# A change to a kernel

A Trainium2 kernel in raw Bass. Each change is traced through the code before it is run; then its result is given, and at the end why.

## The inputs

The reference program's inputs, by name, type and shape:

~~~text
x: float32 [1250, 768]
src: int32 [20000]
dst: int32 [20000]
edge_type_3: int32 [20000]
L0_gnn_W: float32 [768, 768]
L0_gnn_b: float32 [768]
L1_gnn_W1: float32 [3, 768, 768]
L1_gnn_q1: float32 [768, 4]
L1_gnn_k1: float32 [768, 4]
L1_gnn_b1: float32 [768]
L1_gnn_W2: float32 [3, 768, 768]
L1_gnn_q2: float32 [768, 1]
L1_gnn_k2: float32 [768, 1]
L1_gnn_b2: float32 [768]
~~~

## The kernel

This version passes the check below. Parts that the changes do not touch are left out, as marked.

~~~python
from contextlib import ExitStack
import concourse.bass as bass
from concourse import mybir
ALU = mybir.AluOpType
ACT = mybir.ActivationFunctionType
AX = mybir.AxisListType
F32 = mybir.dt.float32
BF16 = mybir.dt.bfloat16
F16 = mybir.dt.float16
I32 = mybir.dt.int32
ds = bass.ds
P = 128
N = 1250
E = 20000
D = 768
R = 3
NT = (N + P - 1) // P
NP_ = NT * P
KT = D // P
LAST = N - (NT - 1) * P
EP, EC = 125, 160
assert EP * EC == E
PAIR = 2 * P
MAXPAIRS = (E + NT * (PAIR - 1)) // PAIR
PAIRS_STEP = 3
NPAIR = R * NT * PAIRS_STEP
assert NPAIR >= MAXPAIRS + 2
T = 2 * NPAIR
HALF = D // 2
RING = 3
ROW = D + 4
ROUND = 12582912.0
NEG = -1.5e38
EPS_LN = 1e-5
EPS_Z = 1e-16
SLOPE = 0.2
def gnn_kernel(nc, x, src, dst, edge_type, W0, b0, W1, q1, k1, b1, W2, q2, k2, b2, out, debug=None):
    HEADS = {1: 4, 2: 1}
# ... lines 39 to 42 left out
    WIDTH = {0: D + 1, 1: D + HEADS[1], 2: D + HEADS[2]}
    rows = {l: nc.dram_tensor(f"rows{l}", [NP_ if l == 0 else R * NP_, WIDTH[l]], F32).ap() for l in (0, 1, 2)}
    keys = {l: nc.dram_tensor(f"keys{l}", [R * NP_, HEADS[l]], F32).ap() for l in (1, 2)}
    with ExitStack() as ctx:
        def sb(name, shape, dt=F32):
            return ctx.enter_context(nc.sbuf_tensor(name, shape, dt))
        def sem(name):
            return ctx.enter_context(nc.semaphore(name))
        ps = ctx.enter_context(nc.psum_tensor("ps", [P, 8, 512], F32))
        psf = ps[:, :, :].rearrange("p b c -> p (b c)")
        xs = sb("xs", [P, NT, D])
        hT = sb("hT", [P, KT, NP_])
        wreg = sb("wreg", [P, 2, KT, D])
        hw0 = wreg[:, :, :, :].rearrange("p a k d -> p (a k d)")[:, 0:NT * D].rearrange("p (t d) -> p t d", t=NT)
        stT = sb("stT", [P, T * P], BF16)
# ... lines 58 to 62 left out
        zw = sb("zw", [P, 2, 2, 4, P])
        negm = hn[:, 0, 0:4 * P].rearrange("p (a b c) -> p a b c", a=2, b=2)
        s16 = sb("s16", [P, 2, P], BF16)
        bias = sb("bias", [P, D])
        etmp = sb("etmp", [P, D])
        mtm = etmp[:, 0:NPAIR * 4]
        qv = etmp[:, NPAIR * 4:NPAIR * 4 + NT * 2 * R * 4].rearrange("p (t q) -> p t q", t=NT)
        stf = stT[:, :].bitcast(F32)
        at = [0]
        def temp(words, dt=F32, parts=P):
            v = stf[0:parts, at[0]:at[0] + words]
            at[0] += words
            assert at[0] <= T * P // 2
            return v if dt == F32 else v.bitcast(dt)
# ... lines 77 to 93 left out
        PB = 4
# ... lines 95 to 98 left out
        iota_f = sb("iota_f", [P, T])
        iota_h = sb("iota_h", [P, T], F16)
        iota_p = sb("iota_p", [P, 1])
        ident = sb("ident", [P, P])
        ident16 = sb("ident16", [P, P], BF16)
        zero16 = sb("zero16", [P, HALF + 2], BF16)
# ... lines 105 to 107 left out
        al = sb("al", [P, T * 4])
        fields = al[:, 0:2 * T].rearrange("p (f c) -> p f c", f=2)
        t_r = al[:, 2 * T:3 * T]
        t_s = al[:, 3 * T:4 * T]
        tl = sb("tl", [P, T])
        idx0 = sb("idx0", [P, T], I32)
        idxr = sb("idxr", [P, T], I32)
        idxs = sb("idxs", [P, 2 * RING], I32)
        kidx = sb("kidx", [P, 2, 2 * PAIRS_STEP], I32)
        rmask = sb("rmask", [P, T, R])
        pj = sb("pj", [P, NT, NPAIR])
        tot = sb("tot", [P, NT])
        cnt = sb("cnt", [P, NT])
        pstart = sb("pstart", [P, 2, NT + 6])
# ... lines 122 to 130 left out
        q16 = sb("q16", [P, NT, 3, R * 4], BF16)
        m16 = sb("m16", [P, NT, 3, 4], BF16)
        mx = sb("mx", [P, NT, 4])
        mxr = sb("mxr", [P, NT, 4])
        kb = sb("kb", [P, 2, 2 * PAIRS_STEP, 4])
        qs = sb("qs", [P, T * 4])
        me = qs
        atmp = sb("atmp", [P, 2 * PAIRS_STEP * 4])
        mt = sb("mt", [P, NPAIR * 4])
        z = sb("z", [P, 4])
        rz = sb("rz", [P, 4])
        qe = ringf[:, 0:T * R * 4]
# ... lines 143 to 149 left out
        pool_c = sem("pool_c")
# ... lines 151 to 157 left out
        slots_ready = sem("slots_ready")
# ... lines 159 to 161 left out
        p_ready = sem("p_ready")
# ... lines 163 to 170 left out
        turn = sem("turn")
# ... lines 172 to 175 left out
        s_w = {l: sem(f"s_w{l}") for l in (1, 2)}
        s_wb = {l: [sem(f"s_wb{l}_{i}") for i in range(2)] for l in (1, 2)}
        stage_in = {l: sem(f"stage_in{l}") for l in (1, 2)}
# ... lines 179 to 182 left out
        qe_done = {l: sem(f"qe_done{l}") for l in (1, 2)}
        qe_read = {l: sem(f"qe_read{l}") for l in (1, 2)}
        qs_ready = sem("qs_ready")
        k_in = {l: [sem(f"k_in{l}_{i}") for i in range(2)] for l in (1, 2)}
        k_used = {l: sem(f"k_used{l}") for l in (1, 2)}
        k_ix = sem("k_ix")
        al_step = {l: sem(f"al_step{l}") for l in (1, 2)}
        nm_step = {l: sem(f"nm_step{l}") for l in (1, 2)}
        z_in = {l: sem(f"z_in{l}") for l in (1, 2)}
        z_done = {l: sem(f"z_done{l}") for l in (1, 2)}
        z_read = {l: sem(f"z_read{l}") for l in (1, 2)}
        m16_ready = sem("m16_ready")
        me_done = {l: sem(f"me_done{l}") for l in (1, 2)}
        me_read = {l: sem(f"me_read{l}") for l in (1, 2)}
# ... lines 197 to 202 left out
        NW = 2 * R * KT
        tbank = [2 * (n % 2) for n in range(NW + NT)] + [4 + 2 * (n % 2) for n in range(2 * NT)]
        def tbuf(n):
            return psf[:, tbank[n] * 512:tbank[n] * 512 + D]
        def load_bounds(eng):
            eng.wait_ge(bounds_ready, 1)
            return [0] + [eng.value_load(bounds[0:1, j:j + 1], min_val=j, max_val=MAXPAIRS) for j in range(1, NT + 1)]
# ... lines 210 to 242 left out
            def relay(l):
                sp.sem_inc(g_in[l], 1)
                with sp.Fori(0, groups) as g:
                    for s in range(2 * RING):
                        sp.wait_ge(g_sem[l][s], 16 * (g + 1))
                        sp.sem_inc(g_in[l], 1)
            relay(0)
            def load_weights(l, r):
                sp.dma_start(wreg[:, r % 2, :, :], Wd[l][r].rearrange("(k p) n -> p k n", p=P)).then_inc(s_wb[l][r % 2], 16)
# ... lines 252 to 294 left out
        def _(pool):
            nc.gpsimd.iota(iota_f[:, :], [[1, T]], base=0, channel_multiplier=0, allow_small_or_imprecise_dtypes=True).then_inc(pool_c, 1)
            nc.gpsimd.iota(iota_h[:, :], [[1, T]], base=0, channel_multiplier=0, allow_small_or_imprecise_dtypes=True).then_inc(pool_c, 1)
            nc.gpsimd.iota(iota_p[:, :], [[0, 1]], base=0, channel_multiplier=1, allow_small_or_imprecise_dtypes=True).then_inc(pool_c, 1)
            nc.gpsimd.memset(half[:, :], -0.5).then_inc(pool_c, 1)
            nc.gpsimd.memset(zero16[:, :], 0.0).then_inc(pool_c, 1)
            nc.gpsimd.memset(ones[:, :], 1.0).then_inc(pool_c, 1)
            pool.wait_ge(pool_c, 6)
            pool.wait_ge(var_ready, 1)
            nc.gpsimd.tensor_tensor(rstd[:, :], vare[:, :], half[:, :], ALU.pow).then_inc(rstd_ready, 1)
            pool.wait_ge(deg_ready, 1)
            nc.gpsimd.tensor_tensor(dinv[:, :], deg[:, :], half[:, :], ALU.pow).then_inc(dinv_ready, 1)
            bnd = load_bounds(pool)
            groups = (bnd[NT] + (RING - 1)) // RING
            def gather_rows(l, idx, ix0):
                with pool.Fori(0, groups) as g:
                    pool.wait_ge(g_in[l], 2 * RING * g + 1)
                    nc.gpsimd.tensor_copy(idxs[:, :], idx[:, ds(g * (2 * RING), 2 * RING)]).then_inc(ix, 1)
                    pool.wait_ge(ix, g + (ix0 + 1))
                    pool.sem_inc(turn, 1)
                    for s in range(2 * RING):
                        if s % 2 == 0:
                            pool.wait_ge(w_used[l], g * (2 * RING) + (s + 2))
                            pool.sem_inc(turn, 1)
                        nc.gpsimd.indirect_dma_start(ring[:, s, 0:WIDTH[l]], None, rows[l], bass.IndirectOffsetOnAxis(idxs[:, s:s + 1], 0)).then_inc(g_sem[l][s], 16)
            pool.wait_ge(slots_ready, 1)
            pool.wait_ge(s_rows0, 16 * (NT + 1))
            gather_rows(0, idx0, 0)
            pool.wait_ge(var_ready, 2)
            nc.gpsimd.tensor_tensor(rstd[:, :], vare[:, :], half[:, :], ALU.pow).then_inc(rstd_ready, 1)
            ix_count = groups
            for l in (1, 2):
                pool.wait_ge(s_keys, 16 * R * l)
                pool.sem_inc(k_used[l], 2)
                with pool.Fori(0, R * NT // 2) as g:
                    for hf in range(2):
                        pool.wait_ge(k_used[l], 2 * g + (hf + 1))
                        nc.gpsimd.tensor_copy(kidx[:, hf, :], idxr[:, ds((2 * g + hf) * (2 * PAIRS_STEP), 2 * PAIRS_STEP)]).then_inc(k_ix, 1)
                        pool.wait_ge(k_ix, 2 * g + (hf + 1 + (l - 1) * R * NT))
                        pool.sem_inc(turn, 1)
                        for s in range(2 * PAIRS_STEP):
                            nc.gpsimd.indirect_dma_start(kb[:, hf, s, 0:HEADS[l]], None, keys[l], bass.IndirectOffsetOnAxis(kidx[:, hf, s:s + 1], 0)).then_inc(k_in[l][hf], 16)
                for hf in range(2):
                    pool.wait_ge(stage_out[l][hf], 16 * R * NT // 2)
                pool.wait_ge(rows_go[l], 1)
                gather_rows(l, idxr, ix_count)
                ix_count = ix_count + groups
        @block.scalar
        def _(act):
            def copy_t(n, out_ap, func=ACT.Copy):
                act.wait_ge(t_ready, n + 1)
                return nc.scalar.activation(out_ap, tbuf(n), func)
# ... lines 347 to 350 left out
            for l in (1, 2):
                act.wait_ge(wt_used, l * R * KT)
                nc.scalar.activation(wqk[l][:, :, :, :],
                                     ps[:, 3 + l, 0:KT * 2 * R * HEADS[l]].rearrange("p (k a q) -> p k a q", k=KT, a=2), ACT.Copy).then_inc(wq_copied, 1)
# ... lines 355 to 368 left out
            for l in (1, 2):
                H = HEADS[l]
# ... lines 371 to 389 left out
                if l == 1:
                    for j in range(NT):
                        act.wait_ge(elu_in, j + 1)
                        nc.scalar.activation(etmp[:, :], etmp[:, :], ACT.Exp).then_inc(elu_exp, 1)
                        if j >= 1:
                            copy_t(NW + 2 * NT + j - 1, hT[:, :, (j - 1) * P:j * P]).then_inc(t_free, 1)
                    copy_t(NW + 3 * NT - 1, hT[:, :, (NT - 1) * P:NT * P]).then_inc(t_free, 1)
        @block.vector
        def _(dve):
            chain = [0]
            def link(ins):
                chain[0] += 1
                ins.then_inc(dve_c, 1)
                dve.wait_ge(dve_c, chain[0])
            V = nc.vector
            V.memset(xs[96:P, NT - 1, :], 0.0).then_inc(xpad, 1)
            dve.wait_ge(pool_c, 6)
            V.tensor_scalar(ident[:, :], iota_f[:, 0:P], iota_p[:, 0:1], None, ALU.is_equal).then_inc(consts, 1)
            V.tensor_scalar(ident16[:, :], iota_f[:, 0:P], iota_p[:, 0:1], None, ALU.is_equal).then_inc(consts, 1)
            V.tensor_scalar(upper[:, :], iota_f[0:EP, 0:P], iota_p[0:EP, 0:1], None, ALU.is_gt).then_inc(consts, 1)
            V.memset(stage[:, :, :], 1.0).then_inc(consts, 1)
            dve.wait_ge(s_edges, 48)
# ... lines 412 to 436 left out
            while s < NT:
                V.tensor_copy(pstart[:, 1 - u, 1:s + 1], pstart[:, u, 1:s + 1])
                link(V.tensor_tensor(pstart[:, 1 - u, s + 1:NT + 1], pstart[:, u, s + 1:NT + 1], pstart[:, u, 1:NT + 1 - s], ALU.add))
                u, s = 1 - u, 2 * s
            V.tensor_copy(bounds[:, :], pstart[:, u, 0:NT + 1]).then_inc(bounds_ready, 1)
            link(V.scalar_tensor_tensor(base[:, :], pstart[:, u, 0:NT], float(PAIR), ps[:, 7, 0:NT], ALU.mult, ALU.add))
            link(V.tensor_scalar(base[:, :], base[:, :], -1.0, None, ALU.add))
# ... lines 444 to 448 left out
            link(V.tensor_scalar(slot_hi, t_b, -ROUND, None, ALU.add))
            link(V.scalar_tensor_tensor(slot_lo, slot_hi, -float(P), t_a, ALU.mult, ALU.add))
            dve.wait_ge(ranks_out, 1)
            for j in range(NT):
                link(V.tensor_scalar(pj[:, j, :], iota_f[:, 0:NPAIR], pstart[:, u, j:j + 1], NEG, ALU.is_lt, ALU.mult))
                link(V.tensor_scalar(mtm[:, 0:NPAIR], iota_f[:, 0:NPAIR], pstart[:, u, j + 1:j + 2], NEG, ALU.is_ge, ALU.mult))
                link(V.tensor_tensor(pj[:, j, :], pj[:, j, :], mtm[:, 0:NPAIR], ALU.add))
            def moments(j):
                V.bn_stats(stats[:, 0, :], xs[:, j, 0:HALF])
                link(V.bn_stats(stats[:, 1, :], xs[:, j, HALF:D]))
                link(V.bn_aggr(mv[:, j, :], stats[:, :, :].rearrange("p a c -> p (a c)")))
# ... lines 460 to 466 left out
            dve.wait_ge(rstd_ready, 1)
            def edge_columns(c0):
                for b in range(PB):
                    dve.wait_ge(perm_free, c0 + (b + 1))
                    V.tensor_scalar(oh_lo[:, b, :], iota_h[0:EP, 0:P], slot_lo[:, ds(c0 + b, 1)], None, ALU.is_equal)
                    V.tensor_scalar(oh_tg[:, b, :], iota_h[0:EP, 0:P], dloc[:, ds(c0 + b, 1)], None, ALU.is_equal)
                    V.tensor_scalar(oh_hi[:, b, 0, :], iota_h[0:EP, :], slot_hi[:, ds(c0 + b, 1)], field1[:, ds(c0 + b, 1)], ALU.is_equal, ALU.mult)
                    V.tensor_scalar(oh_hi[:, b, 1, :], iota_h[0:EP, :], slot_hi[:, ds(c0 + b, 1)], field2[:, ds(c0 + b, 1)], ALU.is_equal, ALU.mult).then_inc(perm_in, 1)
# ... lines 475 to 490 left out
            for r in range(R):
                V.tensor_scalar(rmask[:, :, r], t_r[:, :], float(r), None, ALU.is_equal)
            link(V.scalar_tensor_tensor(t_s[:, :], t_r[:, :], float(NP_), t_s[:, :], ALU.mult, ALU.add))
            V.tensor_copy(idxr[:, :], t_s[:, :]).then_inc(slots_ready, 1)
            dve.wait_ge(slots_ready, 1)
            bnd = load_bounds(dve)
            groups = (bnd[NT] + (RING - 1)) // RING
            def finish0(j):
                dve.wait_ge(w_used[0], 2 * bnd[j + 1] + 2 * RING)
                if j == 0:
                    dve.wait_ge(dinv_ready, 1)
                    dve.wait_ge(s_bias[0], 16)
                bk = 2 * (j % 2)
                link(V.scalar_tensor_tensor(etmp[:, :].rearrange("p (a c) -> p a c", a=2), hw0[:, j, :].rearrange("p (a c) -> p a c", a=2), dinv[:, j:j + 1], ps[:, bk:bk + 2, 0:HALF], ALU.mult, ALU.add))
                dve.sem_inc(acc_free[0], 1)
                link(V.scalar_tensor_tensor(xs[:, j, :], etmp[:, :], dinv[:, j:j + 1], xs[:, j, :], ALU.mult, ALU.add))
                V.tensor_tensor(xs[:, j, :], xs[:, j, :], bias[:, :], ALU.add).then_inc(x1_ready, 1)
                dve.wait_ge(x1_ready, j + 1)
                moments(j)
            for j in range(NT):
                with dve.Fori(bnd[j], bnd[j + 1]) as i:
                    for b in range(2):
                        t = 2 * i + b
                        if b == 0:
                            dve.wait_ge(st_ready, i + 1)
                        V.tensor_scalar(s16[:, b, :], iota_h[:, 0:P], tl[:, ds(t, 1)], None, ALU.is_equal).then_inc(o16_in, 1)
                        dve.wait_ge(g_in[0], t + 2)
                        dve.wait_ge(w_used[0], t + (2 * RING - 1))
                        V.tensor_scalar(zw[:, 0, b, 0, :], iota_f[:, 0:P], tl[:, ds(t, 1)], ring[:, ds((i % RING) * 2 + b, 1), D:D + 1].rearrange("p a c -> p (a c)"), ALU.is_equal, ALU.mult).then_inc(w_in[0], 1)
                if j >= 1:
                    finish0(j - 1)
            finish0(NT - 1)
            V.tensor_scalar(vare[:, :], mv[:, :, 1], EPS_LN, None, ALU.add).then_inc(var_ready, 1)
            for l in (1, 2):
                H = HEADS[l]
                if l == 1:
                    dve.wait_ge(rstd_ready, 2)
                    for j in range(NT):
                        dve.wait_ge(t_ready, NW + NT + j - 1)
                        V.tensor_scalar(hn[:, j % 2, :], xs[:, j, :], mv[:, j, 0:1], rstd[:, j:j + 1], ALU.subtract, ALU.mult).then_inc(hn_ready, 1)
                if l == 2:
                    dve.wait_ge(s_keys, 16 * R)
# ... lines 533 to 541 left out
                        link(V.tensor_tensor(qv[:, :, 0:R * H], qv[:, :, 0:R * H], q16[:, :, part, 0:R * H], ALU.subtract))
                dve.sem_inc(q16_ready, 1)
                dve.wait_ge(g_in[l - 1], 2 * RING * groups + 1)
                link(V.memset(qe[:, 0:T * R * H], 0.0))
                with dve.Fori(0, bnd[NT]) as i:
                    dve.wait_ge(qe_done[l], i + 1)
                    V.tensor_reduce(qe[:, ds(i * (2 * R * H), 2 * R * H)].rearrange("p (b q) -> p b q", b=2),
                                    ps[:, ds(i % 2 + 2, 1), 0:2 * 3 * R * H].rearrange("p o (b c q) -> p (o b) q c", b=2, c=3), AX.X, ALU.add).then_inc(qe_read[l], 1)
                dve.wait_ge(qe_read[l], bnd[NT] + 2)
                qe3 = qe[:, 0:T * R * H].rearrange("p (t h) -> p t h", h=H)
                link(V.tensor_tensor(qe3, qe3, rmask[:, :, :].rearrange("p t r -> p (t r)").unsqueeze(2).to_broadcast([P, T * R, H]), ALU.mult))
                V.tensor_reduce(qs[:, 0:T * H].rearrange("p (t h) -> p t h", h=H), qe[:, 0:T * R * H].rearrange("p (t r h) -> p t h r", r=R, h=H), AX.X, ALU.add).then_inc(rows_go[l], 1)
                dve.wait_ge(rows_go[l], 1)
                dve.sem_inc(z_in[l], 1)
                def maxima(r, n):
                    bk = 4 + 2 * (n % 2)
                    dve.wait_ge(z_done[l], r * (NT * PAIRS_STEP) + (n + 1))
                    V.tensor_reduce(mt[:, ds(r * (NT * PAIRS_STEP * H) + n * H, H)],
                                    psf[:, bk * 512:bk * 512 + 2 * H * P].rearrange("p (b h e) -> p h b e", b=2, h=H), AX.XY, ALU.max).then_inc(z_read[l], 1)
                with dve.Fori(0, R) as r:
                    for nt in range(NT):
                        hf = nt % 2
                        C = 2 * PAIRS_STEP
                        at_ = r * (NT * C * H) + nt * C * H
                        dve.wait_ge(k_in[l][hf], r * (16 * C * NT // 2) + 16 * C * (nt // 2 + 1))
                        V.tensor_tensor(atmp[:, 0:C * H].rearrange("p (c h) -> p c h", h=H), qs[:, ds(at_, C * H)].rearrange("p (c h) -> p c h", h=H), kb[:, hf, :, 0:H], ALU.add).then_inc(k_used[l], 1)
                        dve.wait_ge(k_used[l], r * NT + (nt + 3))
                        V.scalar_tensor_tensor(al[:, ds(at_, C * H)], atmp[:, 0:C * H], SLOPE, atmp[:, 0:C * H], ALU.mult, ALU.max).then_inc(al_step[l], 1)
                        dve.wait_ge(al_step[l], r * NT + (nt + 1))
                        for k in range(PAIRS_STEP):
                            n = nt * PAIRS_STEP + k
                            dve.wait_ge(z_in[l], r * (NT * PAIRS_STEP) + max(n, 1))
                            for b in range(2):
                                tt = r * (NT * C) + (nt * C + 2 * k + b)
                                V.tensor_scalar(negm[:, n % 2, b, :], iota_f[:, 0:P], tl[:, ds(tt, 1)], NEG, ALU.not_equal, ALU.mult).then_inc(nm_step[l], 1)
                            for b in range(2):
                                tt = r * (NT * C) + (nt * C + 2 * k + b)
                                dve.wait_ge(nm_step[l], r * (2 * NT * PAIRS_STEP) + (2 * n + b + 1))
                                for h in range(H):
                                    last = V.tensor_scalar(zw[:, n % 2, b, h, :], negm[:, n % 2, b, :], al[:, ds(tt * H + h, 1)], None, ALU.add)
                            last.then_inc(z_in[l], 1)
                            if n >= 1:
                                maxima(r, n - 1)
                    maxima(r, NT * PAIRS_STEP - 1)
                dve.wait_ge(z_read[l], NPAIR + 2)
                for j in range(NT):
                    m3 = mtm[:, 0:NPAIR * H].rearrange("p (h i) -> p h i", h=H)
                    link(V.tensor_tensor(m3, mt[:, 0:NPAIR * H].rearrange("p (i h) -> p h i", h=H), pj[:, j, :].unsqueeze(1).to_broadcast([P, H, NPAIR]), ALU.add))
                    link(V.tensor_reduce(mx[:, j, 0:H], m3, AX.X, ALU.max))
                link(V.tensor_copy(mxr[:, :, 0:H], mx[:, :, 0:H]))
                for part in range(3):
                    link(V.tensor_copy(m16[:, :, part, 0:H], mxr[:, :, 0:H]))
                    if part < 2:
                        link(V.tensor_tensor(mxr[:, :, 0:H], mxr[:, :, 0:H], m16[:, :, part, 0:H], ALU.subtract))
                link(V.memset(me[:, 0:T * H], 0.0))
                dve.sem_inc(m16_ready, 1)
                with dve.Fori(0, bnd[NT]) as i:
                    dve.wait_ge(me_done[l], i + 1)
                    V.tensor_reduce(me[:, ds(i * (2 * H), 2 * H)].rearrange("p (b q) -> p b q", b=2),
                                    ps[:, ds(i % 2, 1), 0:2 * 3 * H].rearrange("p o (b c q) -> p (o b) q c", b=2, c=3), AX.X, ALU.add).then_inc(me_read[l], 1)
                dve.wait_ge(me_read[l], bnd[NT] + 2)
                link(V.tensor_tensor(me[:, 0:T * H], al[:, 0:T * H], me[:, 0:T * H], ALU.subtract))
                V.tensor_scalar(me[:, 0:T * H], me[:, 0:T * H], 0.0, None, ALU.min).then_inc(al_ready, 1)
                dve.wait_ge(e_ready, l)
                def finish(j):
                    dve.wait_ge(w_used[l], 2 * bnd[j + 1] + 2 * RING)
                    if j == 0:
                        dve.wait_ge(s_bias[l], 16)
                    bk = 2 * (j % 2)
                    W = HALF // 2 + 1
# ... lines 612 to 644 left out
        def _(pe):
            mm = nc.tensor.matmul
            def transposes(n, tile):
                for k in range(KT):
                    last = nc.tensor.transpose(tbuf(n)[:, k * P:(k + 1) * P], tile(k), ident[:, :])
                last.then_inc(t_ready, 1)
# ... lines 651 to 653 left out
            def wq_tile(n):
                l, r, k = tiles[n]
                H = HEADS[l]
                pe.wait_ge(t_free, n + 1)
                o = ps[:, 3 + l, 0:KT * 2 * R * H].rearrange("p (k a r h) -> p k a r h", k=KT, a=2, r=R)[:, k, :, r, :]
                for f in range(KT):
                    last = mm(o, wt[n % 2][:, f * P:(f + 1) * P], qk[l][:, f, :, :], start=(f == 0), stop=(f == KT - 1))
                last.then_inc(wt_used, 1)
# ... lines 662 to 676 left out
            for nt in range(NT):
# ... lines 678 to 687 left out
                with pe.Fori(nt * (EC // NT // PB), (nt + 1) * (EC // NT // PB)) as g:
                    c = PB * g
                    for b in range(PB):
                        pe.wait_ge(perm_in, c + (b + 1))
                        mm(ps[:, 6, 0:2 * T], oh_lo[:, b, :], oh_hi[:, b, :, :].rearrange("p f c -> p (f c)"), start=False, stop=False, skip_group_check=True)
                        mm(ps[:, 7, 0:NT], oh_tg[:, b, :], bucket[:, :, ds(c + b, 1)].rearrange("p j c -> p (j c)"), start=False, stop=False, skip_group_check=True).then_inc(perm_free, 1)
                pe.wait_ge(t_free, n + 1)
                for h in range(2):
                    if nt >= 1:
                        pe.wait_ge(hw_ready, 2 * (nt - 1) + h + 1)
                    for k in range(KT):
                        last = mm(ps[:, 4 + h, 0:HALF], hT[:, k, nt * P:(nt + 1) * P], w0s[:, k, h * HALF:(h + 1) * HALF], start=(k == 0), stop=(k == KT - 1))
                    last.then_inc(p_ready, 1)
            bnd = load_bounds(pe)
            def open_acc(l, j):
                if j >= 2:
                    pe.wait_ge(acc_free[l], j - 1)
                for a in range(2):
                    mm(ps[:, 2 * (j % 2) + a, 0:HALF + 2], zero16[:, 0:P], zero16[:, :], start=True, stop=False, skip_group_check=True)
            pe.sem_inc(w_used[0], 2 * RING)
            pe.sem_inc(st_copied, 2)
            pe.sem_inc(st_ready, 1)
            for j in range(NT):
# ... lines 711 to 722 left out
            for l in (1, 2):
                H = HEADS[l]
                if l == 1:
                    pe.wait_ge(st_copied, bnd[NT] + 2)
                    for nt in range(NT):
                        n = NW + NT + nt
# ... lines 729 to 737 left out
                        last = mm(ps[:, 0, nt * 2 * R * H:(nt + 1) * 2 * R * H], hT[:, k, nt * P:(nt + 1) * P], wqk[l][:, k, :, :].rearrange("p a q -> p (a q)"), start=(k == 0), stop=(k == KT - 1))
                last.then_inc(qv_done, 1)
                pe.wait_ge(q16_ready, l)
                pe.sem_inc(qe_read[l], 2)
                for j in range(NT):
                    with pe.Fori(bnd[j], bnd[j + 1]) as i:
                        pe.wait_ge(qe_read[l], i + 1)
                        for b in range(2):
                            last = mm(ps[:, ds(i % 2 + 2, 1), b * 3 * R * H:(b + 1) * 3 * R * H].rearrange("p o (c q) -> p (o c) q", c=3), stT[:, ds((2 * i + b) * P, P)], q16[:, j, :, 0:R * H], start=True, stop=True)
                        last.then_inc(qe_done[l], 1)
                pe.wait_ge(qe_read[l], bnd[NT] + 2)
                pe.sem_inc(z_read[l], 2)
                pe.sem_inc(stage_in[l], 4)
                with pe.Fori(0, R) as r:
                    for nt in range(NT):
                        if nt == 0:
                            pe.wait_ge(s_w[l], r + 1)
                        for h in range(2):
                            pe.wait_ge(stage_in[l], r * (2 * NT) + (2 * nt + h + 1))
                            for k in range(KT):
                                last = mm(ps[:, 2 * (nt % 2) + h, 0:HALF], hT[:, k, nt * P:(nt + 1) * P], wreg[:, ds(r % 2, 1), k, h * HALF:(h + 1) * HALF].rearrange("p o c -> p (o c)"), start=(k == 0), stop=(k == KT - 1))
                            last.then_inc(p_ready, 1)
                        for k in range(PAIRS_STEP):
                            n = nt * PAIRS_STEP + k
                            pe.wait_ge(z_in[l], r * (NT * PAIRS_STEP) + (n + 2))
                            pe.wait_ge(z_read[l], r * (NT * PAIRS_STEP) + (n + 1))
                            bk = 4 + 2 * (n % 2)
                            for b in range(2):
                                for h in range(H):
                                    c = bk * 512 + (b * H + h) * P
                                    last = nc.tensor.transpose(psf[:, c:c + P], zw[:, n % 2, b, h, :], ident[:, :])
                            last.then_inc(z_done[l], 1)
                pe.wait_ge(m16_ready, l)
                pe.wait_ge(stage_in[l], 4 + 2 * R * NT)
                pe.sem_inc(me_read[l], 2)
                for j in range(NT):
                    with pe.Fori(bnd[j], bnd[j + 1]) as i:
                        pe.wait_ge(me_read[l], i + 1)
                        for b in range(2):
                            last = mm(ps[:, ds(i % 2, 1), b * 3 * H:(b + 1) * 3 * H].rearrange("p o (c q) -> p (o c) q", c=3), stT[:, ds((2 * i + b) * P, P)], m16[:, j, :, 0:H], start=True, stop=True)
                        last.then_inc(me_done[l], 1)
                pe.wait_ge(me_read[l], bnd[NT] + 2)
                pe.sem_inc(w_used[l], 2 * RING)
                for j in range(NT + 1):
                    if j < NT:
                        open_acc(l, j)
                        with pe.Fori(bnd[j], bnd[j + 1]) as i:
                            for b in range(2):
# ... lines 786 to 788 left out
                                W = HALF // 2 + 1
# ... lines 790 to 804 left out
_INS = ['x', 'src', 'dst', 'edge_type_3', 'L0_gnn_W', 'L0_gnn_b', 'L1_gnn_W1', 'L1_gnn_q1', 'L1_gnn_k1', 'L1_gnn_b1',
        'L1_gnn_W2', 'L1_gnn_q2', 'L1_gnn_k2', 'L1_gnn_b2']
def kernel(**inputs):
# ... lines 808 to 813 left out
    for name in _INS:
        a = _np.ascontiguousarray(inputs[name])
        arrays[f"in_{name}"] = a
        args.append(nc.dram_tensor(f"in_{name}", a.shape, _mybir.dt.from_np(a.dtype), kind="ExternalInput").ap())
    out = nc.dram_tensor("out_x", (N, D), F32, kind="ExternalOutput").ap()
# ... lines 819 to 822 left out
~~~

## The check

Each version is built for the chip and then run in the instruction-level simulator with its race detector on. The run must end, and the outputs must be finite and agree with the reference within bounds. A version can fail by a data race, a semaphore race, a deadlock, NaN or inf, wrong values, a read of memory that it has not written, or a refusal by the build. The simulator fills memory that was never written with NaN and refuses most reads of bytes that still belong to an earlier tile.

## Change 1, to the kernel above

~~~diff
--- before.py
+++ after.py
@@ -24,6 +24,13 @@
 MAXPAIRS = (E + NT * (PAIR - 1)) // PAIR
 PAIRS_STEP = 3
 NPAIR = R * NT * PAIRS_STEP
+KB = 2 * PAIRS_STEP
+SPREAD = 6
+SPREAD_W = 64
+MAX_AT = (1, 3, 5, 7, 8, 9)
+MAX_STEPS = (R - 1) * len(MAX_AT)
+assert MAX_STEPS >= NT and len(MAX_AT) % 2 == 0
+assert NPAIR % SPREAD == 0
 assert NPAIR >= MAXPAIRS + 2
 T = 2 * NPAIR
 HALF = D // 2
@@ -65,8 +72,7 @@
         s16 = sb("s16", [P, 2, P], BF16)
         bias = sb("bias", [P, D])
         etmp = sb("etmp", [P, D])
-        mtm = etmp[:, 0:NPAIR * 4]
-        qv = etmp[:, NPAIR * 4:NPAIR * 4 + NT * 2 * R * 4].rearrange("p (t q) -> p t q", t=NT)
+        qv = etmp[:, 0:NT * 2 * R * 4].rearrange("p (t q) -> p t q", t=NT)
         stf = stT[:, :].bitcast(F32)
         at = [0]
         def temp(words, dt=F32, parts=P):
@@ -111,11 +117,10 @@
         t_s = al[:, 3 * T:4 * T]
         tl = sb("tl", [P, T])
         idx0 = sb("idx0", [P, T], I32)
-        idxr = sb("idxr", [P, T], I32)
+        idxr = sb("idxr", [P, T + KB], I32)
         idxs = sb("idxs", [P, 2 * RING], I32)
         kidx = sb("kidx", [P, 2, 2 * PAIRS_STEP], I32)
         rmask = sb("rmask", [P, T, R])
-        pj = sb("pj", [P, NT, NPAIR])
         tot = sb("tot", [P, NT])
         cnt = sb("cnt", [P, NT])
         pstart = sb("pstart", [P, 2, NT + 6])
@@ -135,8 +140,9 @@
         kb = sb("kb", [P, 2, 2 * PAIRS_STEP, 4])
         qs = sb("qs", [P, T * 4])
         me = qs
-        atmp = sb("atmp", [P, 2 * PAIRS_STEP * 4])
-        mt = sb("mt", [P, NPAIR * 4])
+        atmp = sb("atmp", [P, KB * 4])
+        btmp = sb("btmp", [P, KB * 4])
+        ctmp = sb("ctmp", [P, KB * 4])
         z = sb("z", [P, 4])
         rz = sb("rz", [P, 4])
         qe = ringf[:, 0:T * R * 4]
@@ -188,6 +194,8 @@
         k_ix = sem("k_ix")
         al_step = {l: sem(f"al_step{l}") for l in (1, 2)}
         nm_step = {l: sem(f"nm_step{l}") for l in (1, 2)}
+        b_used = {l: sem(f"b_used{l}") for l in (1, 2)}
+        m_chain = {l: sem(f"m_chain{l}") for l in (1, 2)}
         z_in = {l: sem(f"z_in{l}") for l in (1, 2)}
         z_done = {l: sem(f"z_done{l}") for l in (1, 2)}
         z_read = {l: sem(f"z_read{l}") for l in (1, 2)}
@@ -299,7 +307,8 @@
             nc.gpsimd.memset(half[:, :], -0.5).then_inc(pool_c, 1)
             nc.gpsimd.memset(zero16[:, :], 0.0).then_inc(pool_c, 1)
             nc.gpsimd.memset(ones[:, :], 1.0).then_inc(pool_c, 1)
-            pool.wait_ge(pool_c, 6)
+            nc.gpsimd.memset(idxr[:, T:T + KB], 0).then_inc(pool_c, 1)
+            pool.wait_ge(pool_c, 7)
             pool.wait_ge(var_ready, 1)
             nc.gpsimd.tensor_tensor(rstd[:, :], vare[:, :], half[:, :], ALU.pow).then_inc(rstd_ready, 1)
             pool.wait_ge(deg_ready, 1)
@@ -323,17 +332,36 @@
             pool.wait_ge(var_ready, 2)
             nc.gpsimd.tensor_tensor(rstd[:, :], vare[:, :], half[:, :], ALU.pow).then_inc(rstd_ready, 1)
             ix_count = groups
+            kix_count = 0
             for l in (1, 2):
+                H = HEADS[l]
+                batches2 = (bnd[NT] + (2 * PAIRS_STEP - 1)) // (2 * PAIRS_STEP)
+                def ask_keys(hf, batch, n):
+                    nc.gpsimd.tensor_copy(kidx[:, hf, :], idxr[:, ds(batch * KB, KB)]).then_inc(k_ix, 1)
+                    pool.wait_ge(k_ix, n)
+                    pool.sem_inc(turn, 1)
+                    for s in range(KB):
+                        nc.gpsimd.indirect_dma_start(kb[:, hf, s, 0:H], None, keys[l], bass.IndirectOffsetOnAxis(kidx[:, hf, s:s + 1], 0)).then_inc(k_in[l][hf], 16)
+                def score(hf, g):
+                    batch = 2 * g + hf
+                    pool.wait_ge(k_in[l][hf], 16 * KB * g + 16 * KB)
+                    nc.gpsimd.tensor_tensor(atmp[:, 0:KB * H].rearrange("p (c h) -> p c h", h=H), qs[:, ds(batch * (KB * H), KB * H)].rearrange("p (c h) -> p c h", h=H), kb[:, hf, :, 0:H], ALU.add).then_inc(k_used[l], 1)
+                    pool.wait_ge(k_used[l], batch + 1)
+                    nc.gpsimd.tensor_scalar(btmp[:, 0:KB * H], atmp[:, 0:KB * H], 0.0, SLOPE, ALU.min, ALU.mult).then_inc(b_used[l], 1)
+                    nc.gpsimd.tensor_scalar(ctmp[:, 0:KB * H], atmp[:, 0:KB * H], 0.0, None, ALU.max).then_inc(b_used[l], 1)
+                    pool.wait_ge(b_used[l], 2 * batch + 2)
+                    nc.gpsimd.tensor_tensor(al[:, ds(batch * (KB * H), KB * H)], btmp[:, 0:KB * H], ctmp[:, 0:KB * H], ALU.add).then_inc(al_step[l], PAIRS_STEP)
+                    pool.wait_ge(al_step[l], PAIRS_STEP * batch + PAIRS_STEP)
                 pool.wait_ge(s_keys, 16 * R * l)
-                pool.sem_inc(k_used[l], 2)
-                with pool.Fori(0, R * NT // 2) as g:
-                    for hf in range(2):
-                        pool.wait_ge(k_used[l], 2 * g + (hf + 1))
-                        nc.gpsimd.tensor_copy(kidx[:, hf, :], idxr[:, ds((2 * g + hf) * (2 * PAIRS_STEP), 2 * PAIRS_STEP)]).then_inc(k_ix, 1)
-                        pool.wait_ge(k_ix, 2 * g + (hf + 1 + (l - 1) * R * NT))
-                        pool.sem_inc(turn, 1)
-                        for s in range(2 * PAIRS_STEP):
-                            nc.gpsimd.indirect_dma_start(kb[:, hf, s, 0:HEADS[l]], None, keys[l], bass.IndirectOffsetOnAxis(kidx[:, hf, s:s + 1], 0)).then_inc(k_in[l][hf], 16)
+                ask_keys(0, 0, kix_count + 1)
+                pool.wait_ge(qs_ready, l)
+                with pool.Fori(0, batches2) as g:
+                    ask_keys(1, 2 * g + 1, kix_count + (2 * g + 2))
+                    score(0, g)
+                    ask_keys(0, 2 * g + 2, kix_count + (2 * g + 3))
+                    score(1, g)
+                pool.wait_ge(k_in[l][0], 16 * KB * batches2 + 16 * KB)
+                kix_count = kix_count + (2 * batches2 + 1)
                 for hf in range(2):
                     pool.wait_ge(stage_out[l][hf], 16 * R * NT // 2)
                 pool.wait_ge(rows_go[l], 1)
@@ -403,7 +431,7 @@
                 dve.wait_ge(dve_c, chain[0])
             V = nc.vector
             V.memset(xs[96:P, NT - 1, :], 0.0).then_inc(xpad, 1)
-            dve.wait_ge(pool_c, 6)
+            dve.wait_ge(pool_c, 7)
             V.tensor_scalar(ident[:, :], iota_f[:, 0:P], iota_p[:, 0:1], None, ALU.is_equal).then_inc(consts, 1)
             V.tensor_scalar(ident16[:, :], iota_f[:, 0:P], iota_p[:, 0:1], None, ALU.is_equal).then_inc(consts, 1)
             V.tensor_scalar(upper[:, :], iota_f[0:EP, 0:P], iota_p[0:EP, 0:1], None, ALU.is_gt).then_inc(consts, 1)
@@ -449,10 +477,6 @@
             link(V.tensor_scalar(slot_hi, t_b, -ROUND, None, ALU.add))
             link(V.scalar_tensor_tensor(slot_lo, slot_hi, -float(P), t_a, ALU.mult, ALU.add))
             dve.wait_ge(ranks_out, 1)
-            for j in range(NT):
-                link(V.tensor_scalar(pj[:, j, :], iota_f[:, 0:NPAIR], pstart[:, u, j:j + 1], NEG, ALU.is_lt, ALU.mult))
-                link(V.tensor_scalar(mtm[:, 0:NPAIR], iota_f[:, 0:NPAIR], pstart[:, u, j + 1:j + 2], NEG, ALU.is_ge, ALU.mult))
-                link(V.tensor_tensor(pj[:, j, :], pj[:, j, :], mtm[:, 0:NPAIR], ALU.add))
             def moments(j):
                 V.bn_stats(stats[:, 0, :], xs[:, j, 0:HALF])
                 link(V.bn_stats(stats[:, 1, :], xs[:, j, HALF:D]))
@@ -491,10 +515,11 @@
             for r in range(R):
                 V.tensor_scalar(rmask[:, :, r], t_r[:, :], float(r), None, ALU.is_equal)
             link(V.scalar_tensor_tensor(t_s[:, :], t_r[:, :], float(NP_), t_s[:, :], ALU.mult, ALU.add))
-            V.tensor_copy(idxr[:, :], t_s[:, :]).then_inc(slots_ready, 1)
+            V.tensor_copy(idxr[:, 0:T], t_s[:, :]).then_inc(slots_ready, 1)
             dve.wait_ge(slots_ready, 1)
             bnd = load_bounds(dve)
             groups = (bnd[NT] + (RING - 1)) // RING
+            batches2 = (bnd[NT] + (2 * PAIRS_STEP - 1)) // (2 * PAIRS_STEP)
             def finish0(j):
                 dve.wait_ge(w_used[0], 2 * bnd[j + 1] + 2 * RING)
                 if j == 0:
@@ -521,6 +546,13 @@
                     finish0(j - 1)
             finish0(NT - 1)
             V.tensor_scalar(vare[:, :], mv[:, :, 1], EPS_LN, None, ALU.add).then_inc(var_ready, 1)
+            def gather_spread(l, out_, width, done, read):
+                n = 2 * SPREAD
+                with dve.Fori(0, NPAIR // SPREAD) as g:
+                    dve.wait_ge(done, SPREAD * g + SPREAD)
+                    V.tensor_reduce(out_[:, ds(g * (n * width), n * width)].rearrange("p (t q) -> p t q", t=n),
+                                    psf[:, ds((g % 2) * (n * SPREAD_W) + 5 * 512, n * SPREAD_W)].rearrange("p (t x) -> p t x", t=n)[:, :, 0:3 * width].rearrange("p t (c q) -> p t q c", c=3), AX.X, ALU.add).then_inc(read, SPREAD)
+                dve.wait_ge(read, NPAIR + 2 * SPREAD)
             for l in (1, 2):
                 H = HEADS[l]
                 if l == 1:
@@ -542,64 +574,49 @@
                         link(V.tensor_tensor(qv[:, :, 0:R * H], qv[:, :, 0:R * H], q16[:, :, part, 0:R * H], ALU.subtract))
                 dve.sem_inc(q16_ready, 1)
                 dve.wait_ge(g_in[l - 1], 2 * RING * groups + 1)
-                link(V.memset(qe[:, 0:T * R * H], 0.0))
-                with dve.Fori(0, bnd[NT]) as i:
-                    dve.wait_ge(qe_done[l], i + 1)
-                    V.tensor_reduce(qe[:, ds(i * (2 * R * H), 2 * R * H)].rearrange("p (b q) -> p b q", b=2),
-                                    ps[:, ds(i % 2 + 2, 1), 0:2 * 3 * R * H].rearrange("p o (b c q) -> p (o b) q c", b=2, c=3), AX.X, ALU.add).then_inc(qe_read[l], 1)
-                dve.wait_ge(qe_read[l], bnd[NT] + 2)
+                gather_spread(l, qe, R * H, qe_done[l], qe_read[l])
                 qe3 = qe[:, 0:T * R * H].rearrange("p (t h) -> p t h", h=H)
                 link(V.tensor_tensor(qe3, qe3, rmask[:, :, :].rearrange("p t r -> p (t r)").unsqueeze(2).to_broadcast([P, T * R, H]), ALU.mult))
                 V.tensor_reduce(qs[:, 0:T * H].rearrange("p (t h) -> p t h", h=H), qe[:, 0:T * R * H].rearrange("p (t r h) -> p t h r", r=R, h=H), AX.X, ALU.add).then_inc(rows_go[l], 1)
                 dve.wait_ge(rows_go[l], 1)
-                dve.sem_inc(z_in[l], 1)
-                def maxima(r, n):
-                    bk = 4 + 2 * (n % 2)
-                    dve.wait_ge(z_done[l], r * (NT * PAIRS_STEP) + (n + 1))
-                    V.tensor_reduce(mt[:, ds(r * (NT * PAIRS_STEP * H) + n * H, H)],
-                                    psf[:, bk * 512:bk * 512 + 2 * H * P].rearrange("p (b h e) -> p h b e", b=2, h=H), AX.XY, ALU.max).then_inc(z_read[l], 1)
-                with dve.Fori(0, R) as r:
-                    for nt in range(NT):
-                        hf = nt % 2
-                        C = 2 * PAIRS_STEP
-                        at_ = r * (NT * C * H) + nt * C * H
-                        dve.wait_ge(k_in[l][hf], r * (16 * C * NT // 2) + 16 * C * (nt // 2 + 1))
-                        V.tensor_tensor(atmp[:, 0:C * H].rearrange("p (c h) -> p c h", h=H), qs[:, ds(at_, C * H)].rearrange("p (c h) -> p c h", h=H), kb[:, hf, :, 0:H], ALU.add).then_inc(k_used[l], 1)
-                        dve.wait_ge(k_used[l], r * NT + (nt + 3))
-                        V.scalar_tensor_tensor(al[:, ds(at_, C * H)], atmp[:, 0:C * H], SLOPE, atmp[:, 0:C * H], ALU.mult, ALU.max).then_inc(al_step[l], 1)
-                        dve.wait_ge(al_step[l], r * NT + (nt + 1))
-                        for k in range(PAIRS_STEP):
-                            n = nt * PAIRS_STEP + k
-                            dve.wait_ge(z_in[l], r * (NT * PAIRS_STEP) + max(n, 1))
-                            for b in range(2):
-                                tt = r * (NT * C) + (nt * C + 2 * k + b)
-                                V.tensor_scalar(negm[:, n % 2, b, :], iota_f[:, 0:P], tl[:, ds(tt, 1)], NEG, ALU.not_equal, ALU.mult).then_inc(nm_step[l], 1)
-                            for b in range(2):
-                                tt = r * (NT * C) + (nt * C + 2 * k + b)
-                                dve.wait_ge(nm_step[l], r * (2 * NT * PAIRS_STEP) + (2 * n + b + 1))
-                                for h in range(H):
-                                    last = V.tensor_scalar(zw[:, n % 2, b, h, :], negm[:, n % 2, b, :], al[:, ds(tt * H + h, 1)], None, ALU.add)
-                            last.then_inc(z_in[l], 1)
-                            if n >= 1:
-                                maxima(r, n - 1)
-                    maxima(r, NT * PAIRS_STEP - 1)
-                dve.wait_ge(z_read[l], NPAIR + 2)
+                dve.sem_inc(qs_ready, 1)
+                def maxima(j):
+                    bk = 4 + 2 * (j % 2)
+                    dve.wait_ge(z_done[l], j + 1)
+                    V.tensor_reduce(mx[:, j, 0:H], psf[:, bk * 512:bk * 512 + 2 * H * P].rearrange("p (b h e) -> p h b e", b=2, h=H), AX.XY, ALU.max).then_inc(z_read[l], 1)
+                dve.sem_inc(nm_step[l], 1)
+                dve.sem_inc(m_chain[l], 1)
                 for j in range(NT):
-                    m3 = mtm[:, 0:NPAIR * H].rearrange("p (h i) -> p h i", h=H)
-                    link(V.tensor_tensor(m3, mt[:, 0:NPAIR * H].rearrange("p (i h) -> p h i", h=H), pj[:, j, :].unsqueeze(1).to_broadcast([P, H, NPAIR]), ALU.add))
-                    link(V.tensor_reduce(mx[:, j, 0:H], m3, AX.X, ALU.max))
+                    run = zw[:, j % 2, :, 0:H, :]
+                    if j >= 2:
+                        dve.wait_ge(z_done[l], j - 1)
+                    V.memset(run, 2 * NEG).then_inc(m_chain[l], 2)
+                    with dve.Fori(bnd[j], bnd[j + 1]) as i:
+                        dve.wait_ge(al_step[l], i + 1)
+                        for b in range(2):
+                            V.tensor_scalar(negm[:, 0, b, :], iota_f[:, 0:P], tl[:, ds(2 * i + b, 1)], NEG, ALU.not_equal, ALU.mult).then_inc(nm_step[l], 1)
+                        for b in range(2):
+                            dve.wait_ge(nm_step[l], 2 * i + (b + 2))
+                            dve.wait_ge(m_chain[l], 2 * i + (b + 1 + 2 * j + 2))
+                            for h in range(H):
+                                last = V.scalar_tensor_tensor(run[:, b, h, :], negm[:, 0, b, :], al[:, ds((2 * i + b) * H + h, 1)], run[:, b, h, :], ALU.add, ALU.max)
+                            last.then_inc(m_chain[l], 1)
+                    dve.wait_ge(m_chain[l], 2 * bnd[j + 1] + (2 * j + 3))
+                    dve.sem_inc(z_in[l], 1)
+                    if j >= 1:
+                        maxima(j - 1)
+                maxima(NT - 1)
+                dve.sem_inc(z_in[l], MAX_STEPS - NT)
+                dve.sem_inc(z_read[l], 2)
+                dve.wait_ge(z_read[l], NT + 2)
                 link(V.tensor_copy(mxr[:, :, 0:H], mx[:, :, 0:H]))
                 for part in range(3):
                     link(V.tensor_copy(m16[:, :, part, 0:H], mxr[:, :, 0:H]))
                     if part < 2:
                         link(V.tensor_tensor(mxr[:, :, 0:H], mxr[:, :, 0:H], m16[:, :, part, 0:H], ALU.subtract))
-                link(V.memset(me[:, 0:T * H], 0.0))
+                dve.wait_ge(al_step[l], 6 * batches2)
                 dve.sem_inc(m16_ready, 1)
-                with dve.Fori(0, bnd[NT]) as i:
-                    dve.wait_ge(me_done[l], i + 1)
-                    V.tensor_reduce(me[:, ds(i * (2 * H), 2 * H)].rearrange("p (b q) -> p b q", b=2),
-                                    ps[:, ds(i % 2, 1), 0:2 * 3 * H].rearrange("p o (b c q) -> p (o b) q c", b=2, c=3), AX.X, ALU.add).then_inc(me_read[l], 1)
-                dve.wait_ge(me_read[l], bnd[NT] + 2)
+                gather_spread(l, me, H, me_done[l], me_read[l])
                 link(V.tensor_tensor(me[:, 0:T * H], al[:, 0:T * H], me[:, 0:T * H], ALU.subtract))
                 V.tensor_scalar(me[:, 0:T * H], me[:, 0:T * H], 0.0, None, ALU.min).then_inc(al_ready, 1)
                 dve.wait_ge(e_ready, l)
@@ -704,6 +721,20 @@
                     pe.wait_ge(acc_free[l], j - 1)
                 for a in range(2):
                     mm(ps[:, 2 * (j % 2) + a, 0:HALF + 2], zero16[:, 0:P], zero16[:, :], start=True, stop=False, skip_group_check=True)
+            def spread(parts, width, done, read):
+                pe.sem_inc(read, 2 * SPREAD)
+                n = 2 * SPREAD
+                for j in range(NT + 1):
+                    with pe.Fori(bnd[j], bnd[j + 1] if j < NT else NPAIR) as i:
+                        pe.wait_ge(read, i + 1)
+                        for b in range(2):
+                            o = psf[:, ds((i % n) * (2 * SPREAD_W) + (5 * 512 + b * SPREAD_W), 3 * width)]
+                            if j < NT:
+                                last = mm(o.rearrange("p (c q) -> p c q", c=3), stT[:, ds((2 * i + b) * P, P)], parts[:, j, :, 0:width], start=True, stop=True)
+                            else:
+                                last = mm(o, zero16[:, 0:P], zero16[:, 0:3 * width], start=True, stop=True)
+                        last.then_inc(done, 1)
+                pe.wait_ge(read, NPAIR + 2 * SPREAD)
             pe.sem_inc(w_used[0], 2 * RING)
             pe.sem_inc(st_copied, 2)
             pe.sem_inc(st_ready, 1)
@@ -738,45 +769,36 @@
                         last = mm(ps[:, 0, nt * 2 * R * H:(nt + 1) * 2 * R * H], hT[:, k, nt * P:(nt + 1) * P], wqk[l][:, k, :, :].rearrange("p a q -> p (a q)"), start=(k == 0), stop=(k == KT - 1))
                 last.then_inc(qv_done, 1)
                 pe.wait_ge(q16_ready, l)
-                pe.sem_inc(qe_read[l], 2)
-                for j in range(NT):
-                    with pe.Fori(bnd[j], bnd[j + 1]) as i:
-                        pe.wait_ge(qe_read[l], i + 1)
-                        for b in range(2):
-                            last = mm(ps[:, ds(i % 2 + 2, 1), b * 3 * R * H:(b + 1) * 3 * R * H].rearrange("p o (c q) -> p (o c) q", c=3), stT[:, ds((2 * i + b) * P, P)], q16[:, j, :, 0:R * H], start=True, stop=True)
-                        last.then_inc(qe_done[l], 1)
-                pe.wait_ge(qe_read[l], bnd[NT] + 2)
+                spread(q16, R * H, qe_done[l], qe_read[l])
                 pe.sem_inc(z_read[l], 2)
                 pe.sem_inc(stage_in[l], 4)
-                with pe.Fori(0, R) as r:
+                def project(r, nt):
+                    for h in range(2):
+                        pe.wait_ge(stage_in[l], r * (2 * NT) + (2 * nt + h + 1))
+                        for k in range(KT):
+                            o = ds(r % 2, 1)
+                            last = mm(ps[:, 2 * (nt % 2) + h, 0:HALF], hT[:, k, nt * P:(nt + 1) * P], wreg[:, o, k, h * HALF:(h + 1) * HALF].rearrange("p o c -> p (o c)"), start=(k == 0), stop=(k == KT - 1))
+                        last.then_inc(p_ready, 1)
+                pe.wait_ge(s_w[l], 1)
+                for nt in range(NT):
+                    project(0, nt)
+                with pe.Fori(1, R) as r:
+                    pe.wait_ge(s_w[l], r + 1)
                     for nt in range(NT):
-                        if nt == 0:
-                            pe.wait_ge(s_w[l], r + 1)
-                        for h in range(2):
-                            pe.wait_ge(stage_in[l], r * (2 * NT) + (2 * nt + h + 1))
-                            for k in range(KT):
-                                last = mm(ps[:, 2 * (nt % 2) + h, 0:HALF], hT[:, k, nt * P:(nt + 1) * P], wreg[:, ds(r % 2, 1), k, h * HALF:(h + 1) * HALF].rearrange("p o c -> p (o c)"), start=(k == 0), stop=(k == KT - 1))
-                            last.then_inc(p_ready, 1)
-                        for k in range(PAIRS_STEP):
-                            n = nt * PAIRS_STEP + k
-                            pe.wait_ge(z_in[l], r * (NT * PAIRS_STEP) + (n + 2))
-                            pe.wait_ge(z_read[l], r * (NT * PAIRS_STEP) + (n + 1))
-                            bk = 4 + 2 * (n % 2)
+                        project(r, nt)
+                        if nt in MAX_AT:
+                            m = MAX_AT.index(nt)
+                            n = (r - 1) * len(MAX_AT) + m
+                            pe.wait_ge(z_in[l], n + 1)
+                            pe.wait_ge(z_read[l], n + 1)
                             for b in range(2):
                                 for h in range(H):
-                                    c = bk * 512 + (b * H + h) * P
-                                    last = nc.tensor.transpose(psf[:, c:c + P], zw[:, n % 2, b, h, :], ident[:, :])
+                                    c = (4 + 2 * (m % 2)) * 512 + (b * H + h) * P
+                                    last = nc.tensor.transpose(psf[:, c:c + P], zw[:, m % 2, b, h, :], ident[:, :])
                             last.then_inc(z_done[l], 1)
                 pe.wait_ge(m16_ready, l)
                 pe.wait_ge(stage_in[l], 4 + 2 * R * NT)
-                pe.sem_inc(me_read[l], 2)
-                for j in range(NT):
-                    with pe.Fori(bnd[j], bnd[j + 1]) as i:
-                        pe.wait_ge(me_read[l], i + 1)
-                        for b in range(2):
-                            last = mm(ps[:, ds(i % 2, 1), b * 3 * H:(b + 1) * 3 * H].rearrange("p o (c q) -> p (o c) q", c=3), stT[:, ds((2 * i + b) * P, P)], m16[:, j, :, 0:H], start=True, stop=True)
-                        last.then_inc(me_done[l], 1)
-                pe.wait_ge(me_read[l], bnd[NT] + 2)
+                spread(m16, H, me_done[l], me_read[l])
                 pe.sem_inc(w_used[l], 2 * RING)
                 for j in range(NT + 1):
                     if j < NT:
~~~

### Trace

1. Hunks in order.
   - Constants: N=1250 gives NT=10, MAXPAIRS=22550//256=88, NPAIR=90, T=180, KB=6, SPREAD=6, SPREAD_W=64, MAX_STEPS=12.
   - `mtm` is dropped and `qv` moves to the start of `etmp`. `idxr` grows to 186 columns. `pj` and `mt` go; `btmp` and `ctmp` come; `b_used` and `m_chain` are new semaphores.
   - Pool: a seventh memset on `pool_c`; `ask_keys`/`score` replace the key loop, touching `kidx`, `kb`, `atmp`, `btmp`, `ctmp`, `al`, `k_in`, `k_used`, `k_ix`, `al_step`, `qs_ready`.
   - DVE: the wait on `pool_c` becomes 7, `pj` setup goes, and the `idxr` copy is narrowed. `gather_spread` reads banks 5 to 7. Running maxima go in `zw`, using `negm`, `nm_step`, `m_chain`, `z_in`, `z_done`, `z_read`.
   - PE: `spread` writes banks 5 to 7; `project` and transposes at `MAX_AT` replace the old r loop.

2. Space and shapes. Removed are `pj` (3600 B) and `mt` (1440 B); added are two 96 B buffers and 24 B of `idxr`. The footprint shrinks. `qv` needs 240 words of 768. `zero16` has 386 columns and the filler matmul takes 36 or 12. The fullest slot is 3\*12=36 words, under 64. These close.

3. Key scores on Pool. With bnd[NT]=88, batches2=93//6=15, so real batches are 0..29 and the look-ahead batch is 30, columns 180..185. Pool's own `memset(idxr[:, T:T + KB], 0)` writes those, and `pool.wait_ge(pool_c, 7)` orders it. For g=0, `score(0,0)` waits `k_in[l][0]` at 96 after six gathers of 16; the next `ask_keys(0, 2, ...)` comes after `k_used` shows the `kb` half was read. `kidx` half 0 is rewritten only after its DMAs completed. `k_ix` totals 2\*batches2+1 per layer, matching `kix_count`. `al_step` totals 3\*30=90=6\*15. Every operand is in SBUF, legal for GpSimd. `qs` is ready because DVE raises `qs_ready` after `rows_go`. This closes.

4. Running maxima counts. `m_chain` is 1, then 3 after the first memset. For i=0 the waits are 3 (b=0) and 4 (b=1); two increments make 5, and i=1, b=0 wants 5. For j=1 the memset adds 2 and the formula adds 2. The last wait, 2\*bnd[j+1]+2j+3, equals 1+2(j+1)+2\*bnd[j+1]. `nm_step` starts at 1, and the wait 2i+b+2 matches 1+2i+(b+1). `zw` half j%2 is rewritten after `z_done` reaches j-1, which covers step j-2. These counts close.

   Is `negm[:, 0, b, :]` protected before it is rewritten? For b=0 the last read is covered by the next `m_chain` wait. For b=1, the write at i+1 follows `wait_ge(al_step[l], i + 2)` only, which says nothing about the earlier DVE reader; only queue order separates them. The Trainium skill (PSUM page) calls the DVE queue strict FIFO, but does not say that this order alone satisfies a race check. The point stays open.

5. `z_read` counts. PE adds 2; ten `maxima` add 10. After `maxima(NT - 1)`, DVE executes `dve.sem_inc(z_read[l], 2)` and then `dve.wait_ge(z_read[l], NT + 2)`, a wait for 12. The possible total is 14. Can 12 be reached early? Yes: 2 (PE) + 2 (own increment) + 8 maxima. The Trainium skill's PSUM page says a sequencer instruction waits only for earlier ones to be dispatched, so the increment may land while `maxima(8)` or `maxima(9)` is still running. `link(V.tensor_copy(mxr..., mx...))` would then read `mx[:, 9]` unordered. PE wants `z_read` at 12 for n=11, which 2+10 supplies already. So this is a real weakness: a wait that other increments can meet. It occurs late in layer 1.

6. The spread region. PE writes `psf[:, ds((i % 12) * 128 + 5*512 + b*64, 3*width)]`. A bank is 512 words, so four pairs share a bank: slots 0..3 are in bank 5, 4..7 in bank 6, 8..11 in bank 7. `gather_spread` at g=0 reads 768 words from 2560 to 3327: all of bank 5 and the first half of bank 6. At g=1 it reads 3328 to 4095: the second half of bank 6 and bank 7. So the boundary between the two halves falls inside bank 6.

   Is PE kept out of bank 6 during a read? PE starts with `pe.sem_inc(read, 2 * SPREAD)`, giving 12. At i=6 it waits for 7 and at i=7 for 8; both pass at once. DVE's g=0 read needs `done` at 6, which is reached when i=5 completes. From then on PE writes slots 6 and 7 (bank 6, words 3328..3583) with no order against DVE's read of slots 4 and 5 in the same bank.

   Layer 1 has width 12, so the reduction takes 12\*36=432 elements over all partitions; a short matmul takes far less time. PE does not pause between i=5 and i=6 except at a loop boundary.

   Middle trip: g=1 reads slots 6, 7 of bank 6 after `done`=12, while PE at i=16, 17 (slots 4, 5) needs `read` at 17, 18. After g=0 `read` is 18, so these may also run during g=1's read. The overlap recurs. The last trip, g=14, has PE finished at i=89, so it is free.

7. Does disjoint column range excuse it? The Trainium skill's PSUM page says a TensorE write and a VectorE read in one bank and quadrant collide even on disjoint columns, and asks for guarding by bank. Both touch all four quadrants here. The removed code used `ds(i % 2 + 2, 1)`, one whole bank per parity, with waits that kept a bank to one engine. The new wait protects slots, not banks, so nothing orders the two.

8. Remaining places. The bits cleared by `start=True` do no harm in `spread`, because each matmul is a complete group. Fillers run from bnd[NT] to 89, so `done` reaches 90 and the last gather wait of 90 is met; `read` ends at 12+90=102, as both final waits require. `maxima` reads two whole banks (4,5 or 6,7), and the other pair is written meanwhile, so no bank is shared there. Projection uses banks 0..3. For n=10, 11 PE waits for `z_in` at 12; 10 + (MAX_STEPS-NT) gives 12. No cycle appears: Pool waits for `s_keys`, its own gathers and `qs_ready`, none of which needs this layer's maxima, and DVE's maxima need Pool's `al_step`. Parts of `finish`, the transposes and the SP code are left out and are not judged.

9. Weighing. The bank 6 overlap is in the first `spread` of layer 1, from pair 6 on, and follows directly from the counts. The `z_read` shortcut and the `negm` question come afterwards in the same layer. Nothing points to an earlier build refusal. The forecast is a race in PSUM: PE's write of pair 6 or 7 against DVE's first gather, in bank 6.

Verdict before the run: it fails with a data race (chance of passing: 9 in 100).

### Result

The version failed with a data race.

~~~text
PsumBankConflict: PSUM bank conflict (core 0): PE WRITE(ps) and the earlier DVE READ(ps) both use PSUM bank 6, partitions 0-31, and nothing orders them: the earlier instruction is DVE instruction #1169 and engine PE is only synchronized with DVE instructions through #1168.
Prior Instruction I-4381 : DVE TensorReduce out=[dt.float32@ring_set:R[DVE_tmp_4396][[4632, 128], [1, 144]]] in=[dt.float32@ps_set:R[DVE_tmp_4390][[4096, 128], [64, 12], [1, 12], [12, 3]]] op=AluOpType.add axis=AxisListType.X  update:S[qe_read1]+=6
Current Instruction I-9640 :  PE Matmult out=[dt.float32@ps_set:R[PE_tmp_9638][[4096, 128], [1, 36]]] in=[dt.bfloat16@q16_set:[[360, 128], [1, 36]], dt.bfloat16@stT_set:R[PE_tmp_9628][[23040, 128], [1, 128]]] start_tensor_calc=True stop_tensor_calc=True tile_size=(128, 128) tile_position=(0, 0) 
~~~

## Trying a fix

Steps 6 and 7 found it: DVE #1169 is the first `gather_spread` read, `qe_read1` +=6, and PE's unordered write enters shared bank 6. Each half needs its own bank. Step 5's early `z_read` count is mended too, and step 4's open `negm` reuse gets a wait.

~~~diff
--- before.py
+++ after.py
@@ -27,5 +27,5 @@
 KB = 2 * PAIRS_STEP
 SPREAD = 6
-SPREAD_W = 64
+SPREAD_W = 40
 MAX_AT = (1, 3, 5, 7, 8, 9)
 MAX_STEPS = (R - 1) * len(MAX_AT)
@@ -552,5 +552,5 @@
                     dve.wait_ge(done, SPREAD * g + SPREAD)
                     V.tensor_reduce(out_[:, ds(g * (n * width), n * width)].rearrange("p (t q) -> p t q", t=n),
-                                    psf[:, ds((g % 2) * (n * SPREAD_W) + 5 * 512, n * SPREAD_W)].rearrange("p (t x) -> p t x", t=n)[:, :, 0:3 * width].rearrange("p t (c q) -> p t q c", c=3), AX.X, ALU.add).then_inc(read, SPREAD)
+                                    psf[:, ds((g % 2) * 512 + 5 * 512, n * SPREAD_W)].rearrange("p (t x) -> p t x", t=n)[:, :, 0:3 * width].rearrange("p t (c q) -> p t q c", c=3), AX.X, ALU.add).then_inc(read, SPREAD)
                 dve.wait_ge(read, NPAIR + 2 * SPREAD)
             for l in (1, 2):
@@ -594,4 +594,5 @@
                     with dve.Fori(bnd[j], bnd[j + 1]) as i:
                         dve.wait_ge(al_step[l], i + 1)
+                        dve.wait_ge(m_chain[l], 2 * i + (2 * j + 3))
                         for b in range(2):
                             V.tensor_scalar(negm[:, 0, b, :], iota_f[:, 0:P], tl[:, ds(2 * i + b, 1)], NEG, ALU.not_equal, ALU.mult).then_inc(nm_step[l], 1)
@@ -608,5 +609,4 @@
                 maxima(NT - 1)
                 dve.sem_inc(z_in[l], MAX_STEPS - NT)
-                dve.sem_inc(z_read[l], 2)
                 dve.wait_ge(z_read[l], NT + 2)
                 link(V.tensor_copy(mxr[:, :, 0:H], mx[:, :, 0:H]))
@@ -729,5 +729,5 @@
                         pe.wait_ge(read, i + 1)
                         for b in range(2):
-                            o = psf[:, ds((i % n) * (2 * SPREAD_W) + (5 * 512 + b * SPREAD_W), 3 * width)]
+                            o = psf[:, ds(((i // SPREAD) % 2) * 512 + (i % SPREAD) * (2 * SPREAD_W) + (5 * 512 + b * SPREAD_W), 3 * width)]
                             if j < NT:
                                 last = mm(o.rearrange("p (c q) -> p c q", c=3), stT[:, ds((2 * i + b) * P, P)], parts[:, j, :, 0:width], start=True, stop=True)
~~~

Twelve slots of 40 words take 480 of a bank's 512, so the halves lie in banks 5 and 6, and pair 12, the first to reuse bank 5, waits for 13, which needs the first read. `z_read` now ends at 12, exactly what both last waits need; the `m_chain` wait equals the count on entry. New risks are the lowering of `i // SPREAD` and faults in later phases that the first error hid. A pass is likelier than not. Chance of passing: 70 in 100.

The patched version passed the check.

The patched version was not run on a chip. Giving each half its own bank cures the shared-bank fault. The `z_read` and `negm` hunks were not run alone, so neither is proven. The new `m_chain` wait adds order on DVE: a mask can no longer overlap the previous pair's second running maximum, and the later wait for b=0 now repeats it. "the first `gather_spread` read" is likely, since the message names no trip.

## Why change 1 failed

The rule is the one that step 7 names: a TensorE write and a VectorE read in one bank and quadrant collide even on disjoint columns, so a chip would be harmed when they overlap in time (not run). In the kernel before the change, each parity had its own bank (`ds(i % 2 + 2, 1)`), and the credits that guarded a parity therefore guarded its bank.

The trace in hindsight. The forecast was right. Step 6 decided it, by setting 128 words per pair against 512-word banks and the 12 starting credits; step 7 supplied the bank rule.

Two small slips do not touch the verdict. Step 1's "seventh memset on `pool_c`" is Pool's fourth memset and the seventh increment of `pool_c`. In step 8, PE's wait `n + 1` on `z_in` is 11 at n=10 and 12 only at n=11.

Two side counts hold for layer 1 alone. Step 2's "takes 36 or 12" omits layer 2, where the filler takes 9 or 3. Step 8's "reads two whole banks" is 2\*4\*128 = 1024 words in layer 1, but 256 words, half a bank, in layer 2.

The results do not settle step 5's `z_read` shortcut (2 + 2 + 8 = 12) or step 4's `negm` question: the failing run stopped before either, and the patched version had both mended. By the counts, the extra `dve.sem_inc(z_read[l], 2)` was not needed, as 2 + 10 meets both last waits. Step 8's "so no bank is shared there" overlooks that shortcut: with only maxima 0 to 7 finished, 2 + 2 + 8 = 12 also meets PE's `z_read` waits at n=10 and n=11, whose transposes write the banks that `maxima(8)` and `maxima(9)` may still be reading.

To carry over. When a change packs several slots into PSUM as a double buffer between two engines, work out the bank and the 32-partition quadrants of each slot. Where both halves touch one bank and quadrant, the waits must order the two engines' accesses there, since credits that protect only slots do not protect a shared bank.
